# A change to a kernel

A Trainium2 kernel in raw Bass. Each change is traced through the code before it is run; then its result is given, and at the end why.

## The inputs

From the reference program:

~~~python
kernel_name = 'mk_conv_attn_hybrid_d4_conv_nchw512_r4_017889'
~~~

The reference program's inputs, by name, type and shape:

~~~text
x: float32 [8, 128, 16, 16]
L0_conv_Wq: float32 [16, 128]
L0_conv_bq: float32 [16]
L0_conv_Wk: float32 [16, 128]
L0_conv_bk: float32 [16]
L0_conv_Wv: float32 [128, 128]
L0_conv_bv: float32 [128]
L0_conv_gamma: float32 [1]
L0_conv_Wf: float32 [128, 128]
L0_conv_bn_w: float32 [128]
L0_conv_bn_b: float32 [128]
L0_conv_bn_mean: float32 [128]
L0_conv_bn_var: float32 [128]
L1_conv_Wq: float32 [64, 128]
L1_conv_bq: float32 [64]
L1_conv_Wk: float32 [64, 128]
L1_conv_bk: float32 [64]
L1_conv_Wv: float32 [128, 128]
L1_conv_bv: float32 [128]
L1_conv_Ws: float32 [16, 128]
L1_conv_bs: float32 [16]
L1_conv_We: float32 [16, 128]
L1_conv_be: float32 [16]
L2_attn_Wq: float32 [128, 128]
L2_attn_bq: float32 [128]
L2_attn_Wk: float32 [128, 128]
L2_attn_bk: float32 [128]
L2_attn_Wv: float32 [128, 128]
L2_attn_bv: float32 [128]
L2_attn_Wo: float32 [128, 128]
L2_attn_bo: float32 [128]
L2_ffn_gate_w: float32 [128, 8]
L2_ffn_gate_b: float32 [8]
L2_ffn_w1: float32 [8, 128, 512]
L2_ffn_b1: float32 [8, 512]
L2_ffn_w2: float32 [8, 512, 128]
L2_ffn_b2: float32 [8, 128]
L3_attn_Wq: float32 [128, 128]
L3_attn_Wkv: float32 [128, 256]
L3_attn_Wo: float32 [128, 128]
L3_attn_bo: float32 [128]
L3_ffn_router_w: float32 [128, 8]
L3_ffn_w1: float32 [8, 128, 256]
L3_ffn_w2: float32 [8, 256, 128]
L3_ffn_w3: float32 [8, 128, 256]
~~~

## The kernel

This version passes the check below. Parts that the changes do not touch are left out, as marked.

~~~python
from contextlib import ExitStack
import numpy as np
import concourse.bass as bass
from concourse import mybir
F32 = mybir.dt.float32
F32R = mybir.dt.float32r
BF16 = mybir.dt.bfloat16
U32, I32 = mybir.dt.uint32, mybir.dt.int32
ALU = mybir.AluOpType
ACT = mybir.ActivationFunctionType
AX = mybir.AxisListType
P = 128
B = 8
N = 256
S = N // P
T = B * N
# ... lines 17 to 19 left out
E = 8
TOPK = 2
F2 = 512
F3 = 256
CH = 512
NCH = T // CH
BLK = B * P
# ... lines 27 to 34 stand in the diff
    ("Wqk0", 3 * KD), ("Wv0", P), ("Wf0", P), ("W1", 2 * QK1 + P + KD), ("We1", KD), ("ident", P),
    ("bv0", 1), ("bn_w", 1), ("bn_b", 1), ("bn_mean", 1), ("bn_var", 1), ("bq0", 1), ("bk0", 1), ("be1", 1),
    ("gamma", 1), ("bv2", 1), ("bias1", 2 * QK1 + P + KD),
# ... lines 38 to 44 stand in the diff
_at = 0
for _name, _w in PACK:
    AT[_name] = (_at, _at + _w)
    _at += _w
NPACK = _at
class Chain:
    def __init__(self, engine, sem):
        self.engine, self.sem, self.base, self.n, self.total = engine, sem, None, 0, 0
# ... lines 53 to 68 left out
def build(nc, a, out):
    ctx = ExitStack()
    with ctx:
        def sb(name, shape, dt=F32):
            return ctx.enter_context(nc.sbuf_tensor(name, shape, dt))
        def sem(name):
            return ctx.enter_context(nc.semaphore(name))
        ps = ctx.enter_context(nc.psum_tensor("ps", [P, 8, CH], F32))
# ... lines 77 to 79 left out
        def wc(name, lo=0, hi=None, rows=P):
            x, y = AT[name]
            return w[0:rows, x + lo:(y if hi is None else x + hi)]
        ident = wc("ident")
        identb = sb("identb", [P, P], BF16)
        t = sb("t", [P, S, B, P])
        halfs = sb("halfs", [P, B])
        ones = sb("ones", [1, P])
        onesb = sb("onesb", [3, P], BF16)
        bo3p, bo3s, bo3r = sb("bo3p", [3, 3, P], BF16), sb("bo3s", [3, P], BF16), sb("bo3r", [3, P])
        stats = sb("stats", [P, S, B, 6])
# ... lines 91 to 99 stand in the diff
        braw = nc.alloc_sbuf_tensor_at("braw", [2 * E, F2 + P], F32, offset=nc.sbuf_base - 4 * (F2 + P))[:]
        xc = sb("xc", [P, S, B, P])
        lnT = sb("lnT", [P, S, BLK])
        s_zero, s_tri, s_braw, s_bH = sem("zero_rows"), sem("tri_ready"), sem("biases_loaded"), sem("biases_high")
        s_raw2 = [sem("weights2_a"), sem("weights2_b")]
        s_h2, s_l2, s_raw3, s_h3, s_l3 = sem("weights2_h"), sem("weights2_l"), sem("weights3"), sem("weights3_h"), sem("weights3_l")
        wq3H, wq3L = sb("wq3H", [P, 2 * P], F32R), sb("wq3L", [P, 2 * P], F32R)
        wk3H, wk3L = sb("wk3H", [P, 2 * P], F32R), sb("wk3L", [P, 2 * P], F32R)
        wv3H, wv3L = sb("wv3H", [P, P], F32R), sb("wv3L", [P, P], F32R)
        wo3 = sb("wo3", [P, 3, P], BF16)
        wtmp = sb("wtmp", [P, P])
# ... lines 111 to 116 stand in the diff
        s_w, s_w2, s_id = sem("packed_loaded"), sem("rest_loaded"), sem("identb_ready")
        s_set_pe, s_set_v, s_set_p = sem("setup_pe"), sem("setup_dve"), sem("setup_pool")
        s_rot = sem("rotated_ready")
        dve_s, pool_s = sem("dve_steps"), sem("pool_steps")
        L = B // 2
        xs = own("xs", [P, L, CH])
# ... lines 123 to 133 left out
        still = own("still", [P, CH])
        s_still = sem("still")
# ... lines 136 to 150 left out
        def ln_moments(dve, ch, halves, images=range(B)):
# ... lines 152 to 178 left out
        def _(sp):
            early = AT["bias1"][1]
            sp.dma_start(w[:, 0:early], a["pack"][:, 0:early]).then_inc(s_w, 16)
            for p in range(L):
                sp.dma_start(xs[:, p, :].rearrange("c (b n) -> c b n", b=2),
                             a["x"][2 * p:2 * p + 2].rearrange("b c n -> c b n")).then_inc(m[f"xs{p}"], 16)
# ... lines 185 to 192 stand in the diff
            chp.engine = pool
            chp.done(pool.memset(halfs[:], -0.5))
            chp.done(pool.memset(ones[:], 1.0))
            pool.memset(still[:], 0.0).then_inc(s_still, 1)
# ... lines 197 to 203 left out
            pool.tensor_tensor(bn_s[:], wc("bn_w"), bn_inv[:], ALU.mult).then_inc(s_set_p, 1)
# ... lines 205 to 221 left out
            pool.sem_inc(s_rot, 1)
        @block.tensor
        def _(pe):
# ... lines 225 to 230 left out
            def keep_busy(bank, n):
                for _ in range(n):
                    pe.matmul(bank, ident, w[:, 0:CH], start=True, stop=True)
# ... lines 234 to 241 left out
            def energies(p):
# ... lines 243 to 248 left out
                x.then_inc(m["ep"], 1)
# ... lines 250 to 269 left out
            def projections1(half):
                def step(p):
# ... lines 272 to 274 left out
                    for c in range(2):
                        at = (2 * half + c) * P
# ... lines 277 to 311 left out
        def _(act):
            act.wait_ge(s_set_v, 3)
            act.preload_act_table(ACT.Exp)
            def queries_keys(p):
                act.wait_ge(m["qkp"], p + 1)
                act.activation(q0[:, p, :], bank(p, 0)[0:KD], ACT.Identity, bias=wc("bq0", rows=KD)).then_inc(m["qk0"], 1)
                act.activation(k0[:, p, :], bank(p, 0)[2 * KD:3 * KD], ACT.Identity, bias=wc("bk0", rows=3 * KD)[2 * KD:]).then_inc(m["qk0"], 1)
# ... lines 319 to 329 left out
            def keys1(p):
                act.wait_ge(m["kep"], p + 1)
                act.activation(ke1[:, p, :], bank(p, 0)[0:KD], ACT.Identity, bias=wc("be1", rows=KD)).then_inc(m["ke"], 1)
# ... lines 333 to 348 left out
        def _(dve):
# ... lines 350 to 353 left out
            dve.tensor_scalar(gM[:], ps[:, 0, 0:P], wc("gamma"), None, ALU.mult).then_inc(s_set_v, 1)
            dve.tensor_scalar(bn_t[:], ps[:, 0, P:P + 1], wc("gamma"), wc("bn_mean"), ALU.mult, ALU.subtract).then_inc(s_set_v, 1)
            dve.wait_ge(s_set_p, 1)
            dve.wait_ge(s_set_v, 2)
            dve.tensor_scalar(bn_t[:], bn_t[:], bn_s[:], wc("bn_b"), ALU.mult, ALU.add).then_inc(s_set_v, 1)
# ... lines 359 to 361 left out
            def maxima(p):
                dve.wait_ge(m["ep"], p + 1)
                dve.tensor_reduce(nm0[:, p, :], banks(p).rearrange("p a (i n) -> p (a i) n", i=2), AX.X, ALU.max,
                                  negate=True).then_inc(m["nm"], 1)
            def normalise(p):
# ... lines 367 to 369 left out
                dve.tensor_tensor(A0[:, p], A0[:, p], sm0[:, p, :, None].to_broadcast([P, 4, N]), ALU.mult).then_inc(m["an"], 1)
# ... lines 371 to 373 left out
            def projected1(half):
                def step(p):
                    dve.wait_ge(m["prp"], L * half + p + 1)
                    dve.tensor_tensor(pr1[:, p, 2 * half:2 * half + 2], banks(p)[:, :, 0:272],
                                      wc("bias1")[:, None].to_broadcast([P, 2, 272]), ALU.add).then_inc(m["pr"], 1)
                return step
            def gate_sums(p):
# ... lines 381 to 383 left out
                dve.tensor_reduce(g1[:, p, :], qk1[:, p], AX.X, ALU.add).then_inc(m["z"], 1)
            def gate(p):
# ... lines 386 to 390 left out
                dve.tensor_tensor(vd1[:, p], pr1[:, p, :, 2 * QK1:2 * QK1 + P], g1[:, p, :, None].to_broadcast([P, 4, P]), ALU.mult).then_inc(m["vd"], 1)
# ... lines 392 to 395 left out
            def normalise1(p):
# ... lines 397 to 399 left out
                dve.tensor_tensor(a1[:, p], a1[:, p], sm1[:, p, :, None].to_broadcast([P, 2, KD]), ALU.mult).then_inc(m["a1"], 1)
# ... lines 401 to 422 left out
        ln = {n: sem("ln_" + n) for n in "var rst nrm".split()}
        def ln_variance(dve, ch, s):
            ch.wait()
            dve.tensor_scalar(var[:, s, :], mv[:, s, :, 1], LN_EPS, None, ALU.add).then_inc(ln["var"], 1)
        def ln_pool(pool, n, s):
            pool.wait_ge(ln["var"], S * n + s + 1)
            pool.tensor_tensor(rstd[:, s, :], var[:, s, :], halfs[:], ALU.pow).then_inc(ln["rst"], 1)
        def ln_apply(dve, n, s):
            dve.wait_ge(ln["rst"], S * n + s + 1)
# ... lines 432 to 439 left out
        def keep_busy(pe, bank, n):
            for _ in range(n):
                pe.matmul(ps[:, bank, :], ident, w[:, 0:CH], start=True, stop=True)
        def flat(banks):
            return banks.rearrange("p a b -> p (a b)")
        def ln_transposes(pe, n, done, s, bank=0, each=B):
# ... lines 446 to 508 left out
        def _(act):
            act.preload_act_table(ACT.Exp)
            def normalised(s, g):
                act.wait_ge(m2["ltp"], 2 * s + g + 1)
                act.activation(lnT[:, s, g * CH:(g + 1) * CH], ps[:, LB2 + 2 * s + g, :], ACT.Copy).then_inc(m2["lt"], 1)
# ... lines 514 to 520 left out
            def exponentials(s):
                act.wait_ge(m2["ep"], s + 1)
                act.activation(sc2[:, s], sc2[:, s], ACT.Exp).then_inc(m2["e"], 1)
            def sums(s):
                for g in range(2):
                    act.wait_ge(m2["pred"], B * s + 4 * (g + 1))
                    act.activation(oT2[:, s, g * CH:(g + 1) * CH], ps[:, OTB2 + g, :], ACT.Identity, bias=wc("bv2")).then_inc(m2["ot"], 1)
# ... lines 528 to 534 left out
            act.activation(trib[:], wc("tri"), ACT.Copy).then_inc(s_tri, 1)
# ... lines 536 to 546 left out
            act.activation(lnT[:, 0, :], flat(ps[:, 2:4, :]), ACT.Copy).then_inc(gs["lt"], 1)
        @block2.tensor
        def _(pe):
# ... lines 550 to 587 left out
            pe.wait_ge(m2["lt"], 2)
# ... lines 589 to 592 left out
            pe.wait_ge(m2["lt"], 4)
# ... lines 594 to 613 left out
        def _(dve):
# ... lines 615 to 643 left out
            def centre(s):
                dve.wait_ge(m2["red"], B * (s + 1))
                sc = sc2[:, s]
                chv.done(dve.tensor_reduce(mx2[:, s], sc.rearrange("p q k h -> p q h k"), AX.X, ALU.max))
                chv.wait()
                dve.tensor_tensor(sc, sc, mx2[:, s][:, :, None].to_broadcast([P, B, B, H]), ALU.subtract).then_inc(m2["ep"], 1)
            def normalise(s):
# ... lines 651 to 655 left out
                dve.tensor_tensor(sc2[:, s], sc2[:, s], mx2[:, s][:, :, None].to_broadcast([P, B, B, H]), ALU.mult).then_inc(m2["pn"], 1)
# ... lines 657 to 690 left out
        c3 = {n: sem("chunk3_" + n) for n in "var rst nrm tp xh xl".split()}
        c4 = {n: sem("chunk4_" + n) for n in "var rst nrm tp".split()}
# ... lines 693 to 700 left out
        def pair_apply(dve, c, cs=c3):
# ... lines 702 to 705 left out
            k.then_inc(cs["nrm"], 1)
        def pair_bank(c, cs):
            return ps[:, c if cs is c4 else 6 + c % 2, :]
        def pair_transposes(pe, c, cs=c3):
            pe.wait_ge(cs["nrm"], c + 1)
# ... lines 711 to 713 left out
        def pair_high(act, c, cs=c3):
            act.wait_ge(cs["tp"], c + 1)
            act.activation(xH[:, c * CH:(c + 1) * CH], pair_bank(c, cs), ACT.Copy).then_inc(cs["xh"], 1)
        def pair_low(dve, c, cs=c3):
            dve.wait_ge(cs["xh"], c + 1)
            cols = slice(c * CH, (c + 1) * CH)
            dve.tensor_tensor(xL[:, cols], pair_bank(c, cs), xH[:, cols].bitcast(F32), ALU.subtract).then_inc(cs["xl"], 1)
        def pair_columns(c):
# ... lines 722 to 735 stand in the diff
                        x = dve.scalar_tensor_tensor(t[:, s, b, :], y_rows(k, s, b), gk[:, row(layer, s, b), k:k + 1],
                                                     t[:, s, b, :], ALU.mult, ALU.add)
                chv.done(x)
                chv.wait()
        def row(layer, s, b):
# ... lines 741 to 748 stand in the diff
        gathered = [sem(f"ex_gathered{c}") for c in range(NCH)]
        def experts(layer, wHL, n_up, hid, gate_w, gate_b):
            hc = hid // P
            up_cols = n_up * hid
            room.close()
            R, GR = S * B, S * B // 2
            lg = own(f"lg_{layer}", [P, R, E])
            pg = own(f"pg_{layer}", [P, R, E])
            rk = own(f"rk_{layer}", [P, R, E])
            sel = own(f"sel_{layer}", [P, R, TOPK, E])
            gmx = own(f"gmx_{layer}", [P, R])
            cmp = own(f"cmp_{layer}", [P, R, E, E])
# ... lines 761 to 771 stand in the diff
            hraw = own(f"hraw_{layer}", [P, 2, hid])
            hH = hidden[:, 0, 0:2 * hid].rearrange("p (a n) -> p a n", a=2)
            hL = hidden[:, 1, 0:2 * hid].rearrange("p (a n) -> p a n", a=2)
            yo = own(f"yo_{layer}", [P, NYO, P])
            outT = own(f"outT_{layer}", [P, NCH, CH]) if layer == 1 else None
            z0 = {n: layer * counted for n, counted in FIRST.items()}
            ld0 = [layer * 16 * len(range(n, NT, NXG)) for n in range(NXG)]
            st0 = [layer * 16 * len(range(n, NT, NYO)) for n in range(NYO)]
# ... lines 780 to 812 stand in the diff
                        sp.dma_start(out.rearrange("b c n -> c b n")[:, 2 * c:2 * c + 2, :],
                                     outT[:, c, :].rearrange("c (b n) -> c b n", b=2)).then_inc(z["fst"], 16)
                    sp.wait_ge(z["fst"], z0["fst"] + 16 * NCH)
            @blk.gpsimd
            def _(pool):
                chp.engine = pool
                if layer == 0:
                    ln_pool(pool, nn, 1)
                else:
# ... lines 822 to 836 stand in the diff
                        pool.tensor_tensor(wl[:], wc(name), wh[:].bitcast(F32), ALU.subtract).then_inc(w3["l"], 1)
                    pool.wait_ge(w3["h"], 4)
                    pool.tensor_tensor(wtmp[:], wc("Wo3"), wo3[:, 0], ALU.subtract).then_inc(w3["r"], 1)
                    pool.wait_ge(w3["r"], 1)
                    pool.wait_ge(w3["h"], 5)
                    pool.tensor_tensor(wo3[:, 2], wtmp[:], wo3[:, 1], ALU.subtract).then_inc(w3["o"], 1)
# ... lines 843 to 848 left out
                    chp.done(pool.tensor_tensor(bo3p[:, 2], bo3r[:], bo3p[:, 1], ALU.subtract))
                    chp.wait()
                    for i in range(3):
                        chp.done(pool.tensor_scalar(bo3p[:, i], bo3p[:, i], wc("ident", i, i + 1, rows=3), None, ALU.mult))
                    chp.wait()
                    chp.done(pool.tensor_tensor(bo3s[:], bo3p[:, 0], bo3p[:, 1], ALU.add))
# ... lines 855 to 868 stand in the diff
                    act.preload_act_table(ACT.Exp)
                    for name, wh in (("Wq3", wq3H[:]), ("Wk3", wk3H[:]), ("Wv3", wv3H[:]), ("Wo3", wo3[:, 0])):
                        act.activation(wh, wc(name), ACT.Copy).then_inc(w3["h"], 1)
                    for g in range(2):
                        act.wait_ge(gs["ltp"], 2 + g)
                        act.activation(lnT[:, 1, g * CH:(g + 1) * CH], ps[:, 2 + g, :], ACT.Copy).then_inc(z["lt"], 1)
                else:
                    for c in range(NCH):
                        act.wait_ge(c4["tp"], c + 1)
                        act.activation(pair_columns(c), pair_bank(c, c4), ACT.Copy).then_inc(z["lt"], 1)
                for g in range(2):
                    act.wait_ge(z["ep"], z0["ep"] + g + 1)
                    act.activation(pg[:, GR * g:GR * (g + 1), :], lg[:, GR * g:GR * (g + 1), :], ACT.Exp).then_inc(z["e"], 1)
# ... lines 882 to 885 left out
                def high(j):
                    act.wait_ge(z["xt"], z0["xt"] + j + 1)
                    if j >= NX:
                        act.wait_ge(z["up"], z0["up"] + j - NX + 1)
                    act.activation(xa[:, j % NX, :], ps[:, XB + j % 2, 0:P], ACT.Copy).then_inc(z["xh"], 1)
                def activated(j):
                    act.wait_ge(z["up"], z0["up"] + j + 1)
                    if j >= 2:
                        act.wait_ge(z["ht"], z0["ht"] + j - 1)
                    act.activation(hraw[:, j % 2, :], ps[:, HB + j % 2, 0:hid], ACT.Gelu if layer == 0 else ACT.Silu).then_inc(z["act"], 1)
                def hidden_high(j):
                    act.wait_ge(z["ht"], z0["ht"] + j + 1)
                    if j >= 2:
                        act.wait_ge(z["yp"], z0["yp"] + j - 1)
                    act.activation(hH[:, j % 2, :], ps[:, HTB + j % 2, 0:hid], ACT.Copy).then_inc(z["hH"], 1)
# ... lines 901 to 909 left out
                if layer == 1:
                    for c in range(NCH):
                        act.wait_ge(z["ftp"], z0["ftp"] + c + 1)
                        act.activation(outT[:, c, :], ps[:, c, :], ACT.Copy).then_inc(z["fo"], 1)
            @blk.tensor
            def _(pe):
                def logits(r, columns):
                    return pe.matmul(ps[:, LGB[r // GR], r * E:(r + 1) * E], columns, wc(gate_w), start=True, stop=True)
                if layer == 0:
                    for s in range(S):
                        for b in range(B):
                            if s == 0:
                                pe.wait_ge(gs["lt"], 1)
                            elif b % 4 == 0:
                                pe.wait_ge(z["lt"], z0["lt"] + 1 + b // 4)
                            x = logits(row(0, s, b), lnT[:, s, b * P:(b + 1) * P])
                        x.then_inc(z["lgp"], 1)
                        if s == 0:
                            ln_transposes(pe, nn, gs["ltp"], 1, 0, 4)
                else:
                    for c in range(NCH):
                        pair_transposes(pe, c, c4)
                    for c in range(NCH):
                        pe.wait_ge(z["lt"], z0["lt"] + c + 1)
                        for i in range(4):
                            x = logits(row(1, i % 2, 2 * c + i // 2), pair_columns(c)[:, i * P:(i + 1) * P])
                        if c % 2 == 1:
                            x.then_inc(z["lgp"], 1)
                def ranks(g):
                    pe.wait_ge(z["mask"], z0["mask"] + g + 1)
                    lo, end = GR * g, GR * (g + 1) + g
                    o = ps[:, RKB[g], 0:(R + 1) * E].rearrange("p (r e) -> p r e", e=E)
                    pe.matmul(o[:, lo:end], trib[:], maskb[:, lo:end, :], start=True, stop=False)
                    for r in range(end - 1):
                        n = end - max(r + 1, lo)
                        x = pe.matmul(o[:, end - n:end], onesPb[:], maskb[:, r:r + 1, :].to_broadcast([P, n, E]), start=False, stop=r == end - 2)
                    x.then_inc(z["rank"], 1)
# ... lines 947 to 952 stand in the diff
                    pe.wait_ge(z["oh"], z0["oh"] + 1)
                def tile_expert(j):
                    return pe.value_load(ej[0:1, j:j + 1], min_val=0, max_val=E - 1)
                def transposed(j):
                    pe.wait_ge(ld[j % NXG], ld0[j % NXG] + 16 * (j // NXG + 1))
                    if j >= 2:
                        pe.wait_ge(z["xl"], z0["xl"] + j - 1)
                    pe.transpose(ps[:, XB + j % 2, 0:P], xg[:, j % NXG, :], ident).then_inc(z["xt"], 1)
                def up(j):
                    e = tile_expert(j)
                    pe.wait_ge(z["xl"], z0["xl"] + j + 1)
                    if j >= 2:
                        pe.wait_ge(z["act"] if layer == 0 else z["hm"], j - 1)
# ... lines 966 to 971 left out
                    pe.matmul(o, xa[:, j % NX, :], wl, start=False, stop=True).then_inc(z["up"], 1)
                def hidden_transposed(j):
                    pe.wait_ge(z["act"] if layer == 0 else z["hm"], j + 1)
                    if j >= 2:
                        pe.wait_ge(z["hL"], z0["hL"] + j - 1)
                    for h in range(hc):
                        x = pe.transpose(ps[:, HTB + j % 2, h * P:(h + 1) * P], hraw[:, j % 2, h * P:(h + 1) * P], ident)
                    x.then_inc(z["ht"], 1)
                def down(j):
                    e = tile_expert(j)
                    pe.wait_ge(z["hL"], z0["hL"] + j + 1)
                    if j >= 2:
                        pe.wait_ge(z["yo"], z0["yo"] + j - 1)
# ... lines 985 to 993 left out
                    x.then_inc(z["yp"], 1)
# ... lines 995 to 1005 left out
                if layer == 1:
                    for c in range(NCH):
                        pe.wait_ge(z["fin"], z0["fin"] + c + 1)
                        for i in range(4):
                            x = pe.transpose(ps[:, c, i * P:(i + 1) * P], t[:, i % 2, 2 * c + i // 2, :], ident)
                        x.then_inc(z["ftp"], 1)
            @blk.vector
            def _(dve):
                chv.engine = dve
                def chained(x):
                    chv.done(x)
                    chv.wait()
                def centred(g):
                    rows = slice(GR * g, GR * (g + 1))
                    dve.wait_ge(z["lgp"], z0["lgp"] + g + 1)
# ... lines 1021 to 1026 left out
                    dve.tensor_tensor(lg[:, rows], lg[:, rows], gmx[:, rows, None].to_broadcast([P, GR, E]), ALU.subtract).then_inc(z["ep"], 1)
                def masked(g):
                    rows = slice(GR * g, GR * (g + 1))
                    dve.wait_ge(z["e"], z0["e"] + g + 1)
# ... lines 1031 to 1033 left out
                    if g == 0:
                        dve.wait_ge(z["clear"], z0["clear"] + 1)
                    for i in range(E):
                        def expert_i(n):
                            return pg[:, rows, i:i + 1].to_broadcast([P, GR, n])
                        if i > 0:
                            x = dve.tensor_tensor(cmp[:, rows, i, 0:i], pg[:, rows, 0:i], expert_i(i), ALU.is_ge)
                        if i + 1 < E:
                            x = dve.tensor_tensor(cmp[:, rows, i, i + 1:E], pg[:, rows, i + 1:E], expert_i(E - 1 - i), ALU.is_gt)
# ... lines 1043 to 1091 stand in the diff
                        chained(dve.tensor_tensor(gk[:], gk[:], gmx[:, :, None].to_broadcast([P, R, TOPK]), ALU.mult))
                if layer == 0:
                    ln_apply(dve, nn, 1)
                else:
                    ln_moments(dve, chv, range(S), (6, 7))
                    pair_variance(dve, chv, 3, c4)
                    for c in range(1, NCH):
                        pair_apply(dve, c, c4)
# ... lines 1100 to 1109 stand in the diff
                    dve.tensor_tensor(xb[:, j % NX, :], ps[:, XB + j % 2, 0:P], xa[:, j % NX, :].bitcast(F32),
                                      ALU.subtract).then_inc(z["xl"], 1)
                def multiplied(j):
                    dve.wait_ge(z["act"], z0["act"] + j + 1)
                    dve.tensor_tensor(hraw[:, j % 2, :], hraw[:, j % 2, :], ps[:, HB + j % 2, hid:2 * hid], ALU.mult).then_inc(z["hm"], 1)
                def hidden_low(j):
                    dve.wait_ge(z["hH"], z0["hH"] + j + 1)
                    dve.tensor_tensor(hL[:, j % 2, :], ps[:, HTB + j % 2, 0:hid], hH[:, j % 2, :].bitcast(F32), ALU.subtract).then_inc(z["hL"], 1)
                def result(j):
                    dve.wait_ge(z["yp"], z0["yp"] + j + 1)
                    if j >= NYO:
                        dve.wait_ge(st[j % NYO], st0[j % NYO] + 16 * (j // NYO))
                    o = ps[:, YB + j % 2, 0:2 * P]
                    dve.tensor_reduce(yo[:, j % NYO, :], o.rearrange("p (i n) -> p n i", i=2), AX.X, ALU.add).then_inc(z["yo"], 1)
                low(0)
                low(1)
                for p in range(NT + 2):
# ... lines 1127 to 1130 left out
                    if p >= 2:
                        result(p - 2)
                    if p + 2 < NT:
                        low(p + 2)
                    if layer == 0 and 3 <= p < 3 + E:
# ... lines 1136 to 1141 stand in the diff
                        dve.sem_inc(z["fin"], 1)
        room.close()
        wHL3 = ctx.enter_context(nc.sbuf_tensor("wHL3", [P, E, 2, 3 * F3], F32R, side="right"))
        wraw3 = nc.alloc_sbuf_tensor_at("wraw3", [P, E, 2, 3 * F3], F32, offset=nc.sbuf_top)
        experts(0, wHL2, 1, F2, "gate2", "gateb2")
# ... lines 1147 to 1167 left out
        def images(engine, step, around=None):
# ... lines 1169 to 1182 left out
        def fragment(b, g, n):
            return b + (g + n) // 4, (g + n) % 4 // 2, (g + n) % 2
        def ahead(b, g, n):
            return (b, g + n) if g + n < 4 else (b + 1, g + n - 4)
        def by_head(x):
# ... lines 1188 to 1199 stand in the diff
                if b >= 2:
                    pool.wait_ge(m3["v"], b - 1)
                if b % 2 == 0:
                    pool.wait_ge(m3["vf"], max(b // 2, 1))
# ... lines 1204 to 1206 left out
                pool.tensor_tensor(r, v, vp3[:, b, :, :, 0, :], ALU.subtract).then_inc(m3["vr"], 1)
# ... lines 1208 to 1210 left out
                pool.tensor_tensor(vp3[:, b, :, :, 2, :], r, vp3[:, b, :, :, 1, :], ALU.subtract).then_inc(m3["v"], 1)
            split_values(0)
            for b in range(1, B):
                pool.wait_ge(m3["sb"], 4 * b + 1)
# ... lines 1215 to 1218 left out
        def _(act):
# ... lines 1220 to 1224 left out
            def rounded(b, g):
                i = 4 * b + g
                act.wait_ge(m3["sp"], i + 1)
                if not (isinstance(b, int) and i < 2):
                    act.wait_ge(m3["ex"], 4 * (i - 1))
                act.activation(s3[:, g % 2], ps[:, SB + 2 * (g % 2):SB + 2 * (g % 2) + 2, :].rearrange("p a (s n) -> p (a s) n", s=2), ACT.Copy).then_inc(m3["sb"], 1)
# ... lines 1231 to 1273 left out
        def _(pe):
# ... lines 1275 to 1286 left out
            def scores(b, g):
# ... lines 1288 to 1290 left out
                if not (isinstance(b, int) and i < 2):
                    pe.wait_ge(m3["sb"], i - 1)
# ... lines 1293 to 1298 left out
                x.then_inc(m3["sp"], 1)
# ... lines 1300 to 1340 left out
            pe.wait_ge(c3["xl"], 1)
            for n in range(4):
                project(*fragment(0, 0, n), bank=n)
            def project_values(c):
                pe.wait_ge(c3["xl"], c + 1)
# ... lines 1346 to 1385 left out
        def _(dve):
# ... lines 1387 to 1395 left out
            def centre(b, g):
                dve.wait_ge(m3["sb"], 4 * b + g + 1)
# ... lines 1398 to 1401 left out
                for r in range(4):
                    dve.tensor_scalar(s3[:, g % 2, r, :], s3[:, g % 2, r, :], mx3[:, g, r:r + 1], None, ALU.subtract).then_inc(m3["sub"], 1)
            def normalise(b, g):
# ... lines 1405 to 1407 left out
                for r in range(4):
                    dve.tensor_scalar(p3[:, g % 2, r, :], p3[:, g % 2, r, :], sm3[:, g, r:r + 1], None, ALU.mult).then_inc(m3["p"], 1)
# ... lines 1410 to 1414 left out
            def gather(b, half):
                dve.wait_ge(m3["op"], 4 * b + 2 * half + 2)
                if half == 0 and (not isinstance(b, int) or b > 0):
                    dve.wait_ge(m3["otp"], b)
                with nc.allow_low_precision(reason="the reference's output here is bfloat16; the sum itself is float32"):
                    dve.tensor_reduce(by_head(o3b[:])[:, :, 4 * half:4 * half + 4, :],
                                      ps[:, OB, 0:384].rearrange("p (s h a d) -> p s h d a", s=S, h=4, a=3),
                                      AX.X, ALU.add).then_inc(m3["o"], 1)
# ... lines 1423 to 1435 left out
            def summed(c):
# ... lines 1437 to 1488 left out
def _layout(inp):
    def rows(v):
        return np.tile(np.asarray(v).reshape(1, -1), (P, 1))
# ... lines 1492 to 1497 left out
    def slots(x):
        return np.repeat(x.reshape(P, H, 1, DH), 2, axis=2).reshape(P, 2 * H * DH)
# ... lines 1500 to 1504 left out
    parts = {
# ... lines 1506 to 1512 left out
        "bn_mean": col(inp["L0_conv_bn_mean"]), "bn_var": col(inp["L0_conv_bn_var"]),
        "bq0": col(inp["L0_conv_bq"]), "bk0": np.concatenate([np.zeros((2 * KD, 1)), col(inp["L0_conv_bk"])[:P - 2 * KD]]), "be1": col(inp["L1_conv_be"]),
        "gamma": rows(inp["L0_conv_gamma"]), "bv2": col(inp["L2_attn_bv"]),
        "kmask": np.where(np.arange(P) % (2 * DH) < DH, 0.0, -1.0)[:, None],
# ... lines 1517 to 1524 stand in the diff
    pack = np.concatenate([np.asarray(parts[n], np.float32) for n, _ in PACK], 1)
    def down(x, hid):
        return x.reshape(E, hid // P, P, P).transpose(0, 2, 1, 3).reshape(E, P, hid)
    ex2 = np.concatenate([inp["L2_ffn_w1"], down(inp["L2_ffn_w2"], F2)], 2)
    b12 = np.tile(np.concatenate([inp["L2_ffn_b1"], inp["L2_ffn_b2"]], 1), (2, 1))
# ... lines 1530 to 1541 left out
~~~

## The check

Each version is built for the chip and then run in the instruction-level simulator with its race detector on. The run must end, and the outputs must be finite and agree with the reference within bounds. A version can fail by a data race, a semaphore race, a deadlock, NaN or inf, wrong values, a read of memory that it has not written, or a refusal by the build. The simulator fills memory that was never written with NaN and refuses most reads of bytes that still belong to an earlier tile.

## Change 1, to the kernel above

~~~diff
--- before.py
+++ after.py
@@ -27,8 +27,7 @@
 TM = P
 NT = (TOPK * T + E * (TM - 1)) // TM
 TROWS = E * T // TM
-ROWS = (TROWS + E) * TM
-NXG, NX, NYO = 8, 4, 3
+NXG, NX, NYO = 6, 4, 3
 BN_EPS = 1e-5
 LN_EPS = 1e-5
 PACK = [
@@ -38,7 +37,7 @@
     ("Wqkv2", 3 * P), ("Wqk2r", 2 * P), ("Wo2", P), ("gate2", E),
     ("Wq3", 2 * P), ("Wk3", 2 * P), ("Wv3", P), ("Wo3", P), ("router3", E), ("kmask", 1),
     ("bqk2", 2 * P), ("bqk2r", 2 * P), ("bo2", P), ("gateb2", E),
-    ("tri", P), ("steps", TROWS // E), ("upto", E * E), ("tiles", NT), ("regions", E), ("expert", 1), ("lowrow", 1),
+    ("tri", P), ("upto", E * E), ("iota", P), ("place", 1), ("expert", 1), ("lowrow", 1),
     ("bo3", P), ("cosq", B * DH), ("sinq", B * DH), ("cosk", B * DH), ("sink", B * DH),
     ]
 AT = {}
@@ -91,9 +90,8 @@
         mv = sb("mv", [P, S, B, 2])
         var = sb("var", [P, S, B])
         rstd = sb("rstd", [P, S, B])
-        xs_d = nc.dram_tensor("slots_in", [ROWS, P], F32, kind="Internal").ap()
-        ys_d = nc.dram_tensor("slots_out", [NT * TM, P], F32, kind="Internal").ap()
-        idx, idy = sb("idx", [P, S * B, TOPK], U32), sb("idy", [P, S * B, TOPK], U32)
+        xs_d = nc.dram_tensor("rows_in", [1 + TOPK * T, P], F32, kind="Internal").ap()
+        ys_d = nc.dram_tensor("rows_out", [1 + TOPK * T + NT * TM, P], F32, kind="Internal").ap()
         gk = sb("gk", [P, S * B, TOPK])
         trib, onesPb = sb("trib", [P, P], BF16), sb("onesPb", [P, P], BF16)
         bH, biases = sb("bH", [2 * E, F2 + P], F32R), sb("biases", [2 * E, F2 + P], F32R)
@@ -111,6 +109,10 @@
         wb2 = sb("wb2", [P, B, 2 * P])
         bb2 = sb("bb2", [P, B, 2 * P])
         hidden = nc.alloc_sbuf_tensor_at("hidden", [P, 2, B * 2 * P], F32R, offset=nc.sbuf_base - 2 * 4 * B * 2 * P)
+        lanes = nc.alloc_sbuf_tensor_at("lanes", [P, S * B * TOPK, P], BF16, offset=nc.sbuf_base - 2 * 4 * B * 2 * P)
+        rowno = nc.alloc_sbuf_tensor_at("rowno", [P, S * B * TOPK, 2, NT], BF16, offset=nc.sbuf_base - 4 * B * 2 * P)
+        hits = nc.alloc_sbuf_tensor_at("hits", [P, S * B * TOPK, NT], BF16,
+                                       offset=nc.sbuf_base - 4 * B * 2 * P + 2 * S * B * TOPK * 2 * NT)
         room = ExitStack()
         def own(name, shape, dt=F32):
             return room.enter_context(nc.sbuf_tensor(name, shape, dt))
@@ -185,8 +187,7 @@
             sp.dma_start(w[:, early:], a["pack"][:, early:]).then_inc(s_w2, 16)
             sp.dma_start(braw, a["b12"]).then_inc(s_braw, 16)
             sp.wait_ge(s_still, 1)
-            sp.dma_start(xs_d.rearrange("(p a q) c -> p a (q c)", p=P, q=CH // P),
-                         still[:, None, :].to_broadcast([P, ROWS // P // (CH // P), CH])).then_inc(s_zero, 16)
+            sp.dma_start(xs_d[0:1], still[0:1, 0:P]).then_inc(s_zero, 16)
             sp.wait_ge(s_zero, 16)
         @block.gpsimd
         def _(pool):
@@ -722,14 +723,17 @@
             return lnT[:].rearrange("p s n -> p (s n)")[:, c * CH:(c + 1) * CH]
         def y_rows(k, s, b):
             return xc[:, s, b, :] if k == 0 else lnT[:, s, b * P:(b + 1) * P]
-        def gather(pool, layer, c):
-            for b in (2 * c, 2 * c + 1):
-                for s in range(S):
-                    for k in range(TOPK):
-                        pool.indirect_dma_start(y_rows(k, s, b), None, ys_d[:],
-                                                bass.IndirectOffsetOnAxis(idy[:, row(layer, s, b), k:k + 1], 0)).then_inc(gathered[c], 16)
+        def by_place(dram, layer, k, s, images):
+            d = dram[1 + k * T:1 + (k + 1) * T]
+            return d.rearrange("(s b p) c -> s p b c" if layer == 0 else "(b s p) c -> s p b c", s=S, b=B)[s][:, images]
+        def fetch(sp, layer, c):
+            images = slice(2 * c, 2 * c + 2)
+            for s in range(S):
+                sp.dma_start(xc[:, s, images, :], by_place(ys_d, layer, 0, s, images)).then_inc(gathered[c], 16)
+                sp.dma_start(lnT[:, s, 2 * c * P:(2 * c + 2) * P].rearrange("p (b c) -> p b c", b=2),
+                             by_place(ys_d, layer, 1, s, images)).then_inc(gathered[c], 16)
         def combine(dve, layer, c):
-            dve.wait_ge(gathered[c], (layer + 1) * 16 * 2 * S * TOPK)
+            dve.wait_ge(gathered[c], (layer + 1) * 16 * S * TOPK)
             for k in range(TOPK):
                 for b in (2 * c, 2 * c + 1):
                     for s in range(S):
@@ -741,8 +745,9 @@
             return s * B + b if layer == 0 else b * S + s
         def place(layer, r):
             return (r // B, r % B) if layer == 0 else (r % S, r // S)
-        FIRST = dict(lt=2, lgp=2, ep=2, e=2, mask=2, rank=2, idx=2, clear=1, tab=1, sc=16 * TOPK * S * B, xt=NT, xh=NT, xl=NT, up=NT,
-                     act=NT, hm=0, ht=NT, hH=NT, hL=NT, yp=NT, yo=NT, stored=1, fin=0, ftp=0, fo=0, fst=0, oh=0)
+        CHK = 4
+        FIRST = dict(lt=2, lgp=2, ep=2, e=2, mask=2, rank=2, one=CHK, map=1, idx=1, idy=1, clear=1, tab=1, xst=16 * S * TOPK, xt=NT, xh=NT, xl=NT, up=NT,
+                     act=NT, hm=0, ht=NT, hH=NT, hL=NT, yp=NT, yo=NT, fin=0, ftp=0, fo=0, fst=0, oh=0)
         z = {n: sem("ex_" + n) for n in FIRST}
         ld = [sem(f"ex_ld{n}") for n in range(NXG)]
         st = [sem(f"ex_st{n}") for n in range(NYO)]
@@ -761,11 +766,16 @@
             maskb = own(f"maskb_{layer}", [P, R + 1, E], BF16)
             counts = own(f"counts_{layer}", [P, E])
             many = own(f"many_{layer}", [P, E, TROWS // E])
-            ntile, ctile, spare = own(f"ntile_{layer}", [P, E]), own(f"ctile_{layer}", [P, E]), own(f"spare_{layer}", [P, E])
+            ntile, ctile, begin = own(f"ntile_{layer}", [P, E]), own(f"ctile_{layer}", [P, E]), own(f"begin_{layer}", [P, E])
             upto = own(f"upto_{layer}", [P, E, E])
-            past, skip = own(f"past_{layer}", [P, NT, E]), own(f"skip_{layer}", [P, NT, E])
-            ejf, rtf = own(f"ejf_{layer}", [P, NT]), own(f"rtf_{layer}", [P, NT])
-            ej, rt = own(f"ej_{layer}", [P, NT], I32), own(f"rt_{layer}", [P, NT], I32)
+            past = own(f"past_{layer}", [P, NT, E])
+            ejf = own(f"ejf_{layer}", [P, NT])
+            ej = own(f"ej_{layer}", [P, NT], I32)
+            idx, idy = own(f"idx_{layer}", [P, NT], U32), own(f"idy_{layer}", [P, NT], U32)
+            idf, aside = own(f"idf_{layer}", [P, NT]), own(f"aside_{layer}", [P, NT])
+            pos = own(f"pos_{layer}", [P, TOPK, R], I32)
+            parts = own(f"parts_{layer}", [P, 2, R * TOPK], I32)
+            tile_of, lane_of = own(f"tile_of_{layer}", [P, R * TOPK]), own(f"lane_of_{layer}", [P, R * TOPK])
             oh = own(f"oh_{layer}", [2 * E, NT], F32R)
             xg = own(f"xg_{layer}", [P, NXG, P])
             xa, xb = own(f"xa_{layer}", [P, NX, P], F32R), own(f"xb_{layer}", [P, NX, P], F32R)
@@ -780,33 +790,25 @@
             nn = 1 + layer
             XB, HB, HTB, YB = 0, 2, 4, 6
             LGB, RKB = (6, 4), (7, 5)
+            MB, FILL, FILL1, FILL2 = 1, 3, 16, 14
             blk = room.enter_context(nc.Block())
-            def slot_rows(dram, at):
-                return dram.rearrange("(n p) c -> n p c", p=TM)[bass.ds(at, 1)].rearrange("a p c -> p (a c)")
             @blk.sync
             def _(sp):
                 if layer == 0:
                     sp.dma_start(wraw3[:, :, 1, :], a["ex3"].rearrange("e p n -> p e n")).then_inc(s_raw3, 16)
-                def tile_row(j):
-                    return sp.value_load(rt[0:1, j:j + 1], min_val=0, max_val=ROWS // TM - 1)
-                def load(j):
-                    if j >= NXG:
-                        sp.wait_ge(z["xt"], z0["xt"] + j - NXG + 1)
-                    sp.dma_start(xg[:, j % NXG, :], slot_rows(xs_d, tile_row(j))).then_inc(ld[j % NXG], 16)
-                def store(j):
-                    sp.wait_ge(z["yo"], z0["yo"] + j + 1)
-                    sp.dma_start(ys_d[j * TM:(j + 1) * TM], yo[:, j % NYO, :]).then_inc(st[j % NYO], 16)
-                sp.wait_ge(z["tab"], z0["tab"] + 1)
-                sp.wait_ge(z["sc"], z0["sc"] + 16 * TOPK * R)
-                for j in range(NXG):
-                    load(j)
-                for j in range(NT):
-                    store(j)
-                    if j + NXG < NT:
-                        load(j + NXG)
+                    for s in range(S):
+                        sp.wait_ge(ln["nrm"], S * nn + s + 1)
+                        for k in range(TOPK):
+                            sp.dma_start(by_place(xs_d, layer, k, s, slice(0, B)), xc[:, s]).then_inc(z["xst"], 16)
+                else:
+                    sp.wait_ge(c4["nrm"], NCH)
+                    for s in range(S):
+                        for k in range(TOPK):
+                            sp.dma_start(by_place(xs_d, layer, k, s, slice(0, B)), xc[:, s]).then_inc(z["xst"], 16)
                 for n in range(NYO):
                     sp.wait_ge(st[n], st0[n] + 16 * len(range(n, NT, NYO)))
-                sp.sem_inc(z["stored"], 1)
+                for c in range(NCH):
+                    fetch(sp, layer, c)
                 if layer == 1:
                     for c in range(NCH):
                         sp.wait_ge(z["fo"], z0["fo"] + c + 1)
@@ -822,15 +824,6 @@
                     pair_pool(pool, 3, c4)
                 pool.memset(cmp[:], 0.0)
                 pool.memset(maskb[:, R:R + 1, :], 0.0).then_inc(z["clear"], 1)
-                for g in range(2):
-                    pool.wait_ge(z["idx"], z0["idx"] + g + 1)
-                    if layer == 0 and g == 0:
-                        pool.wait_ge(s_zero, 16)
-                    for r in range(GR * g, GR * (g + 1)):
-                        s, b = place(layer, r)
-                        for k in range(TOPK):
-                            pool.indirect_dma_start(xs_d[0:E * T], bass.IndirectOffsetOnAxis(idx[:, r, k:k + 1], 0),
-                                                    xc[:, s, b, :], None).then_inc(z["sc"], 16)
                 if layer == 0:
                     for i, (name, wh, wl) in enumerate((("Wq3", wq3H, wq3L), ("Wk3", wk3H, wk3L), ("Wv3", wv3H, wv3L))):
                         pool.wait_ge(w3["h"], i + 1)
@@ -855,14 +848,26 @@
                     chp.wait()
                     chp.done(pool.tensor_tensor(bo3s[:], bo3s[:], bo3p[:, 2], ALU.add))
                     chp.wait()
-                    for e in range(E):
-                        pool.wait_ge(s_h3, e + 1)
-                        pool.tensor_tensor(wHL3[:, e, 1, :], wraw3[:, e, 1, :], wHL3[:, e, 0, :].bitcast(F32),
-                                           ALU.subtract).then_inc(s_l3, 1)
-                else:
-                    pool.wait_ge(z["stored"], z0["stored"] + 1)
-                    for c in range(NCH):
-                        gather(pool, layer, c)
+                def gather(j):
+                    if j >= NXG:
+                        pool.wait_ge(z["xt"], z0["xt"] + j - NXG + 1)
+                    pool.indirect_dma_start(xg[:, j % NXG, :], None, xs_d[:],
+                                            bass.IndirectOffsetOnAxis(idx[:, j:j + 1], 0)).then_inc(ld[j % NXG], 16)
+                def scatter(j):
+                    pool.wait_ge(z["yo"], z0["yo"] + j + 1)
+                    pool.indirect_dma_start(ys_d[:], bass.IndirectOffsetOnAxis(idy[:, j:j + 1], 0),
+                                            yo[:, j % NYO, :], None).then_inc(st[j % NYO], 16)
+                if layer == 0:
+                    pool.wait_ge(s_zero, 16)
+                pool.wait_ge(z["xst"], z0["xst"] + 16 * S * TOPK)
+                pool.wait_ge(z["idx"], z0["idx"] + 1)
+                for j in range(NXG):
+                    gather(j)
+                pool.wait_ge(z["idy"], z0["idy"] + 1)
+                for j in range(NT):
+                    scatter(j)
+                    if j + NXG < NT:
+                        gather(j + NXG)
             @blk.scalar
             def _(act):
                 if layer == 0:
@@ -947,6 +952,14 @@
                 pe.wait_ge(s_tri, 1)
                 for g in range(2):
                     ranks(g)
+                keep_busy(pe, FILL, FILL1)
+                for q in range(CHK):
+                    pe.wait_ge(z["one"], z0["one"] + q + 1)
+                    for i in range(q * R * TOPK // CHK, (q + 1) * R * TOPK // CHK):
+                        x = pe.matmul(ps[:, MB, 0:2 * NT], lanes[:, i, :], rowno[:, i].rearrange("p a n -> p (a n)"),
+                                      start=i == 0, stop=i == R * TOPK - 1)
+                x.then_inc(z["map"], 1)
+                keep_busy(pe, FILL, FILL2)
                 pe.wait_ge(s_l2 if layer == 0 else s_l3, E)
                 pe.wait_ge(z["tab"], z0["tab"] + 1)
                 if layer == 0:
@@ -1043,49 +1056,64 @@
                     chained(x)
                     chained(dve.tensor_reduce(rk[:, rows], cmp[:, rows], AX.X, ALU.add))
                     dve.tensor_scalar(maskb[:, rows], rk[:, rows], TOPK - 0.5, None, ALU.is_lt).then_inc(z["mask"], 1)
-                def slots(g):
-                    rows = slice(GR * g, GR * (g + 1))
-                    dve.wait_ge(z["rank"], z0["rank"] + g + 1)
-                    rankb = ps[:, RKB[g], 0:R * E].rearrange("p (r e) -> p r e", r=R)[:, rows]
-                    chained(dve.tensor_tensor(lg[:, rows], rankb, wc("regions")[:, None].to_broadcast([P, GR, E]), ALU.add))
-                    for k in range(TOPK):
-                        x = dve.scalar_tensor_tensor(sel[:, rows, k, :], rk[:, rows], float(k), lg[:, rows], ALU.is_equal, ALU.mult)
-                    chained(x)
-                    with nc.allow_low_precision(reason="a row's number: one whole number and zeros, summed in float32"):
-                        dve.tensor_reduce(idx[:, rows], sel[:, rows], AX.X, ALU.add).then_inc(z["idx"], 1)
-                def tables():
-                    chained(dve.tensor_copy(counts[:], ps[:, RKB[1], R * E:(R + 1) * E]))
+                def starts():
+                    dve.wait_ge(z["rank"], z0["rank"] + 2)
+                    chained(dve.tensor_scalar(counts[:], ps[:, RKB[1], R * E:(R + 1) * E], 1.0 / TM, None, ALU.mult))
                     chained(dve.tensor_tensor(many[:], counts[:, :, None].to_broadcast([P, E, TROWS // E]),
-                                              wc("steps")[:, None].to_broadcast([P, E, TROWS // E]), ALU.is_gt))
+                                              wc("iota", 0, TROWS // E)[:, None].to_broadcast([P, E, TROWS // E]), ALU.is_gt))
                     chained(dve.tensor_reduce(ntile[:], many[:], AX.X, ALU.add))
-                    dve.tensor_scalar(spare[:], ntile[:], -1.0, float(TROWS // E), ALU.mult, ALU.add)
                     chained(dve.tensor_tensor(upto[:], ntile[:, None].to_broadcast([P, E, E]), wc("upto").rearrange("p (i e) -> p i e", i=E), ALU.mult))
                     chained(dve.tensor_reduce(ctile[:], upto[:], AX.X, ALU.add))
-                    chained(dve.tensor_tensor(past[:], ctile[:, None].to_broadcast([P, NT, E]), wc("tiles")[:, :, None].to_broadcast([P, NT, E]), ALU.is_le))
-                    dve.tensor_reduce(ejf[:], past[:], AX.X, ALU.add)
-                    chained(dve.tensor_tensor(skip[:], past[:], spare[:, None].to_broadcast([P, NT, E]), ALU.mult))
-                    chained(dve.tensor_reduce(rtf[:], skip[:], AX.X, ALU.add))
-                    dve.tensor_tensor(rt[:], rtf[:], wc("tiles"), ALU.add)
+                    chained(dve.tensor_tensor(begin[:], ctile[:], ntile[:], ALU.subtract))
+                def slots():
+                    for g in range(2):
+                        rows = slice(GR * g, GR * (g + 1))
+                        rankb = ps[:, RKB[g], 0:R * E].rearrange("p (r e) -> p r e", r=R)[:, rows]
+                        x = dve.scalar_tensor_tensor(lg[:, rows], begin[:, None].to_broadcast([P, GR, E]), float(TM), rankb, ALU.mult, ALU.add)
+                    chained(x)
+                    for k in range(TOPK):
+                        x = dve.scalar_tensor_tensor(sel[:, :, k, :], rk[:], float(k), lg[:], ALU.is_equal, ALU.mult)
+                    chained(x)
+                    with nc.allow_low_precision(reason="a slot's number: one whole number and zeros, summed in float32"):
+                        chained(dve.tensor_reduce(pos[:].rearrange("p k r -> p r k"), sel[:], AX.X, ALU.add))
+                    flatpos = pos[:].rearrange("p k r -> p (k r)")
+                    dve.tensor_scalar(parts[:, 0], flatpos, 7, None, ALU.logical_shift_right)
+                    chained(dve.tensor_scalar(parts[:, 1], flatpos, TM - 1, None, ALU.bitwise_and))
+                    dve.tensor_copy(tile_of[:], parts[:, 0])
+                    chained(dve.tensor_copy(lane_of[:], parts[:, 1]))
+                    RK = R * TOPK
+                    chained(dve.tensor_tensor(hits[:], tile_of[:, :, None].to_broadcast([P, RK, NT]),
+                                              wc("iota", 0, NT)[:, None].to_broadcast([P, RK, NT]), ALU.is_equal))
+                    dve.tensor_scalar(rowno[:, :, 0], hits[:], wc("place"), None, ALU.mult)
+                    dve.scalar_tensor_tensor(rowno[:, :, 1], wc("iota", 0, RK)[:, :, None].to_broadcast([P, RK, NT]), float(P), hits[:], ALU.mult, ALU.mult)
+                    for q in range(CHK):
+                        some = slice(q * RK // CHK, (q + 1) * RK // CHK)
+                        dve.tensor_tensor(lanes[:, some], lane_of[:, some, None].to_broadcast([P, RK // CHK, P]),
+                                          wc("iota")[:, None].to_broadcast([P, RK // CHK, P]), ALU.is_equal).then_inc(z["one"], 1)
+                def tables():
+                    chained(dve.tensor_tensor(past[:], ctile[:, None].to_broadcast([P, NT, E]), wc("iota", 0, NT)[:, :, None].to_broadcast([P, NT, E]), ALU.is_le))
+                    chained(dve.tensor_reduce(ejf[:], past[:], AX.X, ALU.add))
                     chained(dve.tensor_scalar(ejf[:], ejf[:], float(E - 1), None, ALU.min))
                     dve.tensor_copy(ej[:], ejf[:]).then_inc(z["tab"], 1)
                     if layer == 0:
                         dve.wait_ge(s_bH, 1)
                         dve.scalar_tensor_tensor(biases[:], bH[:].bitcast(F32), wc("lowrow", rows=2 * E), braw, ALU.mult, ALU.add)
                         dve.tensor_scalar(oh[:], ejf[0:2 * E, :], wc("expert", rows=2 * E), None, ALU.is_equal).then_inc(z["oh"], 1)
+                def rows_of_slots():
+                    dve.wait_ge(z["map"], z0["map"] + 1)
+                    byparts = ps[:, MB, 0:2 * NT].rearrange("p (a n) -> p n a", a=2)
+                    with nc.allow_low_precision(reason="a row's number: two whole numbers, summed in float32"):
+                        dve.tensor_reduce(idx[:], byparts, AX.X, ALU.add).then_inc(z["idx"], 1)
+                    dve.tensor_scalar(aside[:], wc("iota", 0, NT), float(TM), wc("place"), ALU.mult, ALU.add)
+                    chained(dve.tensor_reduce(idf[:], byparts, AX.X, ALU.add))
+                    chained(dve.tensor_scalar(aside[:], aside[:], float(TOPK * T), None, ALU.add))
+                    chained(dve.scalar_tensor_tensor(aside[:], idf[:], 0.0, aside[:], ALU.is_equal, ALU.mult))
+                    dve.tensor_tensor(idy[:], idf[:], aside[:], ALU.add).then_inc(z["idy"], 1)
                 def gates():
                     for k in range(TOPK):
                         x = dve.scalar_tensor_tensor(sel[:, :, k, :], rk[:], float(k), pg[:], ALU.is_equal, ALU.mult)
                     chained(x)
                     chained(dve.tensor_reduce(gk[:], sel[:], AX.X, ALU.add))
-                    chained(dve.tensor_tensor(ctile[:], ctile[:], ntile[:], ALU.subtract))
-                    chained(dve.scalar_tensor_tensor(ctile[:], ctile[:], float(TM), wc("regions"), ALU.mult, ALU.subtract))
-                    chained(dve.tensor_tensor(lg[:], lg[:], ctile[:, None].to_broadcast([P, R, E]), ALU.add))
-                    for k in range(TOPK):
-                        x = dve.scalar_tensor_tensor(sel[:, :, k, :], rk[:], float(k), lg[:], ALU.is_equal, ALU.mult)
-                    chained(x)
-                    with nc.allow_low_precision(reason="a row's number: one whole number and zeros, summed in float32"):
-                        x = dve.tensor_reduce(idy[:], sel[:], AX.X, ALU.add)
-                    chained(x)
                     if layer == 1:
                         chained(dve.tensor_reduce(gmx[:], gk[:], AX.X, ALU.add))
                         chained(dve.reciprocal(gmx[:], gmx[:]))
@@ -1100,10 +1128,11 @@
                 centred(0)
                 masked(0)
                 centred(1)
-                slots(0)
                 masked(1)
-                slots(1)
+                starts()
+                slots()
                 tables()
+                rows_of_slots()
                 gates()
                 def low(j):
                     dve.wait_ge(z["xh"], z0["xh"] + j + 1)
@@ -1136,6 +1165,10 @@
                         if p == 3:
                             dve.wait_ge(s_raw3, 16)
                         dve.tensor_copy(wHL3[:, p - 3, 0, :], wraw3[:, p - 3, 1, :]).then_inc(s_h3, 1)
+                    if layer == 0 and 4 + E <= p < 4 + 2 * E:
+                        e = p - 4 - E
+                        dve.wait_ge(s_h3, e + 1)
+                        dve.tensor_tensor(wHL3[:, e, 1, :], wraw3[:, e, 1, :], wHL3[:, e, 0, :].bitcast(F32), ALU.subtract).then_inc(s_l3, 1)
                 if layer == 1:
                     for c in range(NCH):
                         combine(dve, layer, c)
@@ -1188,12 +1221,8 @@
             return x.rearrange("p s (h d) -> p s h d", h=H)
         @block4.gpsimd
         def _(pool):
-            gather(pool, 0, 0)
-            gather(pool, 0, 1)
             pair_pool(pool, 0)
-            gather(pool, 0, 2)
             pair_pool(pool, 1)
-            gather(pool, 0, 3)
             pair_pool(pool, 2)
             pair_pool(pool, 3)
             def split_values(b):
@@ -1517,8 +1546,8 @@
         "bias1": rows(np.concatenate([inp[f"L1_conv_b{n}"] for n in "qkvs"])),
         "bqk2": rows(np.concatenate([bq, bk])), "bqk2r": rows(np.concatenate([swap(bq), swap(bk)])),
         "bo2": rows(inp["L2_attn_bo"]), "gateb2": rows(inp["L2_ffn_gate_b"]), "bo3": rows(inp["L3_attn_bo"]),
-        "tri": np.triu(np.ones((P, P)), 1), "steps": rows(np.arange(TROWS // E) * TM), "upto": rows(np.tril(np.ones((E, E)))),
-        "tiles": rows(np.arange(NT)), "regions": rows(np.arange(E) * T), "expert": np.arange(P)[:, None] % E,
+        "tri": np.triu(np.ones((P, P)), 1), "upto": rows(np.tril(np.ones((E, E)))),
+        "iota": rows(np.arange(P)), "place": np.arange(P)[:, None] + 1.0, "expert": np.arange(P)[:, None] % E,
         "lowrow": np.where(np.arange(P) < E, 0.0, -1.0)[:, None],
         "cosq": rows(cos * DH ** -0.5), "sinq": rows(sin * DH ** -0.5), "cosk": rows(cos), "sink": rows(sin),
     }
~~~

### Trace

1. The hunks in order.
 - Constants: `ROWS` goes, `NXG` 8→6.
 - `PACK`: "steps", "tiles" and "regions" go; "iota" and "place" come.
 - `xs_d`, `ys_d` become row-ordered DRAM; the global `idx`, `idy` go.
 - `lanes`, `rowno`, `hits` are laid over `hidden`.
 - The zero fill shrinks to row 0.
 - Pool's result gather becomes SP's `fetch` on `gathered[c]`.
 - `FIRST` gains one, map, idy, xst.
 - New per-layer tiles appear.
 - SP writes `xs_d`; Pool does the indirect gather (`ld`) and scatter (`st`).
 - PE adds matmuls into `MB`=1 and fillers into `FILL`=3.
 - DVE gets `starts`, `slots`, `tables`, `rows_of_slots`, and the low half of `wHL3`.
 - block4 loses its gathers; `_layout` fills the new columns.

2. Constants. NT = (4096+1016)//128 = 39; TROWS = 128, so TROWS//E = 16; R = 16 and R*TOPK = 32. "iota" is 128 wide and serves the 16, 32, 39 and 128 column slices. `_layout` supplies "iota" and "place" under those names. No printed line still uses the removed names.

3. Do the overlays fit? `hidden` is 16384 bytes. `lanes` takes 32·128·2 = 8192 bytes, the first half. `rowno` takes 32·2·39·2 = 4992 bytes from 8192, and `hits` takes 2496 from 13184, ending at 15680. They fit without overlapping each other. ACT's `hH` write later reuses `lanes`; it waits `z["ht"]`, raised by a PE transpose issued after the map matmuls. The Trainium skill states that matmuls complete in program order, so `lanes` has been read by then. `hL` follows `hH`. Closed.

4. Values. i = k*R + r; `rowno` part 0 is p+1 (at most 128) and part 1 is 128·i (at most 3968 = 31·128). Both are exact in bf16. The sum 1 + k·2048 + 128r + p equals the row that `by_place` names for either layer order: s*B+b for layer 0, b*S+s for layer 1. Each slot gets at most one hit, so the fp32 sum is exact. `begin*TM + rank` splits into tile (shift 7) and lane (and 127). Correct.

5. Empty slots: idf = 0, so idx = 0 reads the zeroed row 0, and idy = 4096 + 128j + p + 1. The largest is 4096+4864+128 = 9088; `ys_d` has 1+4096+4992 = 9089 rows. In bounds, and disjoint from real rows 1..4096.

6. Does Pool's gather see its data? It waits `s_zero` 16, `xst` 64 (2·2 DMAs of 16) and `idx`. Layer 1 waits 128 in total, with `z0["xst"]` = 64. gather(0)..gather(5) fill six `xg` slots; gather(6) waits `xt` ≥ 1; the last, gather(38), waits 33. PE's unchanged wait on `ld[j % NXG]` counts 16·(j//6+1). scatter(j) waits `yo` j+1, and result(j) from j = 3 waits `st`. No cycle shows: gathers run six tiles ahead.

7. Fetch: SP waits for all `st`, 13 scatters each, then issues four DMAs per chunk, 64 on `gathered[c]`. `combine` waits 64, then 128. The `xst` reads of `xc` precede the gathers, and hence `st`. Each DVE combine waits for the full count. Ordered.

8. `FILL` bank 3: at layer 0 ACT reads it for `lnT` g=1, and PE waits `z["lt"]` 2 before its last logits; at layer 1 PE waits `lt` for c = 3. PE then fills it and later overwrites it itself. The low half of `wHL3` on DVE runs at p = 12..19 of 41, behind `s_h3`. Both close.

9. Who reads bank 1, and until when? PE writes `ps[:, MB, 0:78]` and raises `z["map"]`. DVE reads it twice: `dve.tensor_reduce(idx[:], byparts, ...).then_inc(z["idx"], 1)`, then, after the `aside` op, `chained(dve.tensor_reduce(idf[:], byparts, ...))`. The `idx` increment belongs to the first read only.

10. Who writes bank 1 next? `pe.transpose(ps[:, XB + j % 2, 0:P], ...)` with XB = 0: tile 0 goes to bank 0, tile 1 to bank 1, columns 0..127, covering the 78 still being read. For j = 1 its only wait is `ld[1]` ≥ 16, because the `xl` wait starts at j = 2. `ld[1]` comes from gather(1), which waits `xst`, `s_zero` and `idx`, never `idy`; Pool waits `idy` only after all six gathers. So the chain is idx read → gather(1) → transpose(1), and the `idf` read stands outside it.

11. Does another PE wait cover it? Before the tiles PE waits `s_l2`/`s_l3`, `tab`, and in layer 0 `oh`. DVE raises `tab` and `oh` in `tables()`, before `rows_of_slots()`. up(0) waits `xl` ≥ 1, which DVE raises in low(0) after `gates()`; that would order the read if up(0) stood before transposed(1). The PE loop is left out (995 to 1005). DVE does low(0) and low(1) before its loop and low(p+2) inside it, which fits a PE that transposes two tiles ahead, but the order is not printed.

12. Is time a cover? The gather's fixed cost is about 2 µs, against a short DVE reduce, so the values are probably right. That is not an ordering: the detector asks for a wait. The Trainium skill says TensorE writing and VectorE reading one bank and quadrant together is a collision, and that a guard goes by bank.

13. Weighing. Arithmetic, bounds, overlays and counts close. The exposed place is bank 1: the `idf` read is after the only increment that releases transposed(1). With the tile order suggested by DVE's two leading `low` calls, nothing orders the two. The forecast is a data race on that PSUM bank, with a pass possible if the left-out order puts up(0) first or the detector goes by time.

Verdict before the run: it fails with a data race (chance of passing: 42 in 100).

### Result

The version failed with a data race.

~~~text
PsumBankConflict: PSUM bank conflict (core 0): PE WRITE(ps) and the earlier DVE READ(ps) both use PSUM bank 1, partitions 0-31, and nothing orders them: the earlier instruction is DVE instruction #293 and engine PE is only synchronized with DVE instructions through #291.
Prior Instruction I-5381 : DVE TensorReduce out=[dt.float32@idf_0_set:[[39, 128], [1, 39]]] in=[dt.float32@ps_set+512:[[4096, 128], [1, 39], [39, 2]]] op=AluOpType.add axis=AxisListType.X  update:S[dve_steps]++1
Current Instruction I-2072 :  PE Matmult wait:S[ex_ld1]>=16 out=[dt.float32@ps_set+512:[[4096, 128], [1, 128]]] in=[dt.float32@w_set+592:[[4166, 128], [1, 128]], dt.float32@xg_0_set+128:[[768, 128], [1, 128]]] start_tensor_calc=True stop_tensor_calc=True is_transpose=True tile_size=(128, 128) tile_position=(0, 0)  update:S[ex_xt]++1
~~~

## Trying a fix

Steps 9 and 10 found this fault. The earlier DVE read I-5381 is the `idf` reduce at `ps_set+512`, bank 1; PE's I-2072 is `transposed(1)`, waiting only `S[ex_ld1]>=16`. PE knows DVE through #291, not #293. The repair can make the `idx` release follow the bank's last read. Reading bank 1 once and taking `idx` from `idf` does so without another wait.

~~~diff
--- before.py
+++ after.py
@@ -1103,8 +1103,7 @@
                     dve.wait_ge(z["map"], z0["map"] + 1)
                     byparts = ps[:, MB, 0:2 * NT].rearrange("p (a n) -> p n a", a=2)
-                    with nc.allow_low_precision(reason="a row's number: two whole numbers, summed in float32"):
-                        dve.tensor_reduce(idx[:], byparts, AX.X, ALU.add).then_inc(z["idx"], 1)
                     dve.tensor_scalar(aside[:], wc("iota", 0, NT), float(TM), wc("place"), ALU.mult, ALU.add)
                     chained(dve.tensor_reduce(idf[:], byparts, AX.X, ALU.add))
+                    dve.tensor_copy(idx[:], idf[:]).then_inc(z["idx"], 1)
                     chained(dve.tensor_scalar(aside[:], aside[:], float(TOPK * T), None, ALU.add))
                     chained(dve.scalar_tensor_tensor(aside[:], idf[:], 0.0, aside[:], ALU.is_equal, ALU.mult))
~~~

`chained` makes DVE wait for the `idf` reduce before the copy that raises `z["idx"]`, so gather(1), `ld[1]` and `transposed(1)` all follow the only read of bank 1. The copy converts whole numbers up to 4096, exact in float32, to U32. No count or space changes. The remaining risk is a second fault that this one hid, in the scatters, in `fetch` or in layer 1, whose printed waits appear to close. Chance of passing: 79 in 100.

The patched version passed the check.

The run confirms that the patch cures the fault in the simulator (the patched version was not run on a chip). The change is kept; given up is the release of `idx` before the `idf` reduce, so the first gathers now also wait for that reduce and the copy. The forecast's "the only read of bank 1" holds for the map: `high(j)` and `low(j)` read bank 1 as well, for odd tiles. That `chained` waits for the `idf` reduce rests on the body of `Chain`, which is left out (lines 53 to 68). The printed code shows no other place to mend.

## Why change 1 failed

The rule, from the Trainium skill's PSUM page, is that TensorE and another engine are kept apart by bank and quadrant, so a read of a bank must be ordered against another engine's write to the same quadrant of that bank, and here the map had to be read before the transpose overwrote it. Before the change no map stood in bank 1: `idx` was summed from `sel` in SBUF, and the rank reads behind it were in banks 7 and 5, so the first tile transposes had no such read to wait for.

On a chip the PSUM page says such an overlap raises `PSUM_COLLISION` and colliding reads mostly return wrong data. Nothing in the program forbids it, though the gather's latency makes the overlap unlikely; not run.

The trace in hindsight. The forecast was right, and by the true cause. Steps 9 and 10 decided it, and both hold. Steps 11 and 13 left a doubt, because the PE tile loop is left out and up(0) could have stood first; the message settles it, since PE was not ordered behind the second read when it wrote. Step 11's two-ahead order was a guess from DVE's `low` calls. Step 12's timing remark did not sway the detector. The patched version passed with the order of the PE loop untouched.

To carry over. When a semaphore raised by one PSUM read lets another engine reuse the bank, check that any read of that bank and quadrant after the increment is ordered before the reuse by some other wait, or move the increment behind it, and trace the release through every intermediate engine and DMA.
